# Prefix-pass rework: running suffix sum kept in PSUM, normalisation issued earlier, mixer weight loads staggered

A Trainium2 kernel in raw Bass for eight cores, reviewed for correctness before it was run.

## The reference

~~~python
import numpy as np
import jax
import jax.numpy as jnp
def _softmax(x, axis=-1):
    return jax.nn.softmax(x, axis=axis)
def _gelu(x):
    return jax.nn.gelu(x, approximate=True)
def _silu(x):
    return jax.nn.silu(x)
def _sigmoid(x):
    return jax.nn.sigmoid(x)
def _layernorm(x, axis=-1, eps=1e-5):
    m = jnp.mean(x, axis=axis, keepdims=True)
    v = jnp.var(x, axis=axis, keepdims=True)
    return (x - m) / jnp.sqrt(v + eps)
def _scatter_add(tgt, idx, src, axis=0):
    return tgt.at[idx].add(src)
def _segment_sum(src, seg, n):
    return jax.ops.segment_sum(src, seg, n)
kernel_name = 'mk_prb_d1_jaxref_1024_c77b11'
def setup_inputs(seed: int = 0):
    np.random.seed(seed)
    _w = jnp.asarray
    def _L0_attn_setup():
        import jax, jax.numpy as jnp
        import numpy as np
        B, T, D = (2, 2048, 1024)
        H, DK, DV, M = (4, 256, 256, 256)
        GATE_NORM = 8.0
        SCALE = 1.0
        EPS = 1e-05
        def _gsa(q, k, v, s, f, scale):
            Bb, Hh = (q.shape[1], q.shape[2])
            gk = jnp.exp(f)
            def step1(S, inp):
                qt, kt, st, gt = inp
                S = S * gt[..., None, :] + kt[..., :, None] * st[..., None, :]
                return (S, jnp.einsum('bhk,bhkm->bhm', qt * scale, S))
            S0k = jnp.zeros((Bb, Hh, DK, M), q.dtype)
            _, ok = jax.lax.scan(step1, S0k, (q, k, s, gk))
            qv = jax.nn.softmax(ok, axis=-1)
            def step2(S, inp):
                qt, st, vt, gt = inp
                S = S * gt[..., :, None] + st[..., :, None] * vt[..., None, :]
                return (S, jnp.einsum('bhm,bhmv->bhv', qt, S))
            S0v = jnp.zeros((Bb, Hh, M, DV), q.dtype)
            _, ov = jax.lax.scan(step2, S0v, (qv, s, v, gk))
            return ov
        key = jax.random.key(seed)
        ks = jax.random.split(key, 7)
        w = lambda k, shp: jax.random.normal(k, shp, dtype=jnp.float32) * 0.02
        return {'hidden_states': jax.random.normal(ks[0], (B, T, D), dtype=jnp.float32), 'Wq': w(ks[1], (H * DK, D)), 'Wk': w(ks[2], (H * DK, D)), 'Wv': w(ks[3], (H * DV, D)), 'Wf': w(ks[4], (H * M, D)), 'g_w': jnp.ones((H * DV,), dtype=jnp.float32), 'Wo': w(ks[5], (D, H * DV))}
    _L0_attn_in = _L0_attn_setup()
    def _L0_ffn_setup():
        import jax, jax.numpy as jnp
        import numpy as np
        HIDDEN = 1024
        INNER = 4096
        def _weight_quant(w):
            scale = 1.0 / jnp.clip(jnp.mean(jnp.abs(w)), 1e-05)
            wq = jnp.clip(jnp.round(w * scale), -1.0, 1.0) / scale
            return w + jax.lax.stop_gradient(wq - w)
        def _act_quant(x):
            scale = 127.0 / jnp.clip(jnp.max(jnp.abs(x), axis=-1, keepdims=True), 1e-05)
            xq = jnp.clip(jnp.round(x * scale), -128.0, 127.0) / scale
            return x + jax.lax.stop_gradient(xq - x)
        def _bitlinear(x, w):
            return jnp.einsum('bsi,oi->bso', _act_quant(x), _weight_quant(w))
        key = jax.random.key(seed)
        k0, k1, k2, k3 = jax.random.split(key, 4)
        x = jax.random.normal(k0, (4, 2048, HIDDEN), dtype=jnp.float32)
        w_gate = jax.random.normal(k1, (INNER, HIDDEN), dtype=jnp.float32) / np.sqrt(HIDDEN)
        w_up = jax.random.normal(k2, (INNER, HIDDEN), dtype=jnp.float32) / np.sqrt(HIDDEN)
        w_down = jax.random.normal(k3, (HIDDEN, INNER), dtype=jnp.float32) / np.sqrt(INNER)
        return {'x': x, 'w_gate': w_gate, 'w_up': w_up, 'w_down': w_down}
    _L0_ffn_in = _L0_ffn_setup()
    _d = {
        "L0_attn_hidden_states": _L0_attn_in["hidden_states"],
        "L0_attn_Wq": _L0_attn_in["Wq"],
        "L0_attn_Wk": _L0_attn_in["Wk"],
        "L0_attn_Wv": _L0_attn_in["Wv"],
        "L0_attn_Wf": _L0_attn_in["Wf"],
        "L0_attn_g_w": _L0_attn_in["g_w"],
        "L0_attn_Wo": _L0_attn_in["Wo"],
        "L0_ffn_w_gate": _L0_ffn_in["w_gate"],
        "L0_ffn_w_up": _L0_ffn_in["w_up"],
        "L0_ffn_w_down": _L0_ffn_in["w_down"],
    }
    _x0 = _d["L0_attn_hidden_states"]
    _d["L0_attn_hidden_states"] = jax.random.normal(jax.random.fold_in(jax.random.key(seed), 1), (4, 4096, 1024), dtype=_x0.dtype)
    del _x0
    return _d
def reference(L0_attn_hidden_states, L0_attn_Wq, L0_attn_Wk, L0_attn_Wv, L0_attn_Wf, L0_attn_g_w, L0_attn_Wo, L0_ffn_w_gate, L0_ffn_w_up, L0_ffn_w_down):
    def _L0_attn_ref(hidden_states, Wq, Wk, Wv, Wf, g_w, Wo):
        import jax, jax.numpy as jnp
        import numpy as np
        B, T, D = (2, 2048, 1024)
        H, DK, DV, M = (4, 256, 256, 256)
        GATE_NORM = 8.0
        SCALE = 1.0
        EPS = 1e-05
        def _gsa(q, k, v, s, f, scale):
            Bb, Hh = (q.shape[1], q.shape[2])
            gk = jnp.exp(f)
            def step1(S, inp):
                qt, kt, st, gt = inp
                S = S * gt[..., None, :] + kt[..., :, None] * st[..., None, :]
                return (S, jnp.einsum('bhk,bhkm->bhm', qt * scale, S))
            S0k = jnp.zeros((Bb, Hh, DK, M), q.dtype)
            _, ok = jax.lax.scan(step1, S0k, (q, k, s, gk))
            qv = jax.nn.softmax(ok, axis=-1)
            def step2(S, inp):
                qt, st, vt, gt = inp
                S = S * gt[..., :, None] + st[..., :, None] * vt[..., None, :]
                return (S, jnp.einsum('bhm,bhmv->bhv', qt, S))
            S0v = jnp.zeros((Bb, Hh, M, DV), q.dtype)
            _, ov = jax.lax.scan(step2, S0v, (qv, s, v, gk))
            return ov
        Bb, Tt, Dd = hidden_states.shape
        q = (hidden_states @ Wq.T).reshape(Bb, Tt, H, DK)
        k = (hidden_states @ Wk.T).reshape(Bb, Tt, H, DK)
        v = (hidden_states @ Wv.T).reshape(Bb, Tt, H, DV)
        f = (hidden_states @ Wf.T).reshape(Bb, Tt, H, M)
        q = jax.nn.silu(q)
        k = jax.nn.silu(k)
        v = jax.nn.silu(v)
        f = jax.nn.log_sigmoid(f) / GATE_NORM
        s = 1.0 - jnp.exp(f)
        tm = lambda x: jnp.transpose(x, (1, 0, 2, 3))
        ov = _gsa(tm(q), tm(k), tm(v), tm(s), tm(f), SCALE)
        o = jnp.transpose(ov, (1, 0, 2, 3)).reshape(Bb, Tt, H * DV)
        o = jax.nn.silu(o)
        o32 = o.astype(jnp.float32)
        rms = o32 * jax.lax.rsqrt(jnp.mean(o32 * o32, axis=-1, keepdims=True) + EPS)
        return (rms * g_w).astype(hidden_states.dtype) @ Wo.T
    def _L0_ffn_ref(x, w_gate, w_up, w_down):
        import jax, jax.numpy as jnp
        import numpy as np
        HIDDEN = 1024
        INNER = 4096
        def _weight_quant(w):
            scale = 1.0 / jnp.clip(jnp.mean(jnp.abs(w)), 1e-05)
            wq = jnp.clip(jnp.round(w * scale), -1.0, 1.0) / scale
            return w + jax.lax.stop_gradient(wq - w)
        def _act_quant(x):
            scale = 127.0 / jnp.clip(jnp.max(jnp.abs(x), axis=-1, keepdims=True), 1e-05)
            xq = jnp.clip(jnp.round(x * scale), -128.0, 127.0) / scale
            return x + jax.lax.stop_gradient(xq - x)
        def _bitlinear(x, w):
            return jnp.einsum('bsi,oi->bso', _act_quant(x), _weight_quant(w))
        gate = jax.nn.silu(_bitlinear(x, w_gate))
        up = _bitlinear(x, w_up)
        return _bitlinear(gate * up, w_down)
    x = L0_attn_hidden_states
    xn = _layernorm(x, axis=-1)
    x = x + _L0_attn_ref(xn, L0_attn_Wq, L0_attn_Wk, L0_attn_Wv, L0_attn_Wf, L0_attn_g_w, L0_attn_Wo) + _L0_ffn_ref(xn, L0_ffn_w_gate, L0_ffn_w_up, L0_ffn_w_down)
    return x
~~~

## The kernel before

This version passed the check below.

Parts that the change does not touch are left out, as marked.

~~~python
import numpy as np
from contextlib import ExitStack
import concourse.bass as bass
import concourse.mybir as mybir
from concourse.bass_utils import run_bass_kernel_spmd
F32 = mybir.dt.float32
F32R = mybir.dt.float32r
BF16 = mybir.dt.bfloat16
FP8 = mybir.dt.float8e4
I8 = mybir.dt.int8
AF = mybir.ActivationFunctionType
ALU = mybir.AluOpType
AXX = mybir.AxisListType.X
T = 4096
D = 1024
TOWN = 2048
NP = 16
NO = 16
INNER = 4096
class Lane:
    def __init__(self, key, sems):
        self.key = key
# ... lines 23 to 26 left out
    def waits(self, toks):
# ... lines 28 to 42 left out
        return sorted(need.items())
    def __call__(self, fn, *toks, mark=True):
        w = self.waits(toks)
        if mark:
            self.n += 1
        self.ops.append((w, fn, (self.key, 1) if mark else None))
        return (self.key, self.n) if mark else None
    def play(self, e):
        for w, fn, inc in self.ops:
# ... lines 52 to 58 left out
class Slot:
# ... lines 60 to 62 left out
    def go(self, lane, fn, *toks):
        w = lane.waits([*toks, (self.key, self.n) if self.n else None])
        self.n += 16
        lane.ops.append((w, fn, (self.key, 16)))
        return (self.key, self.n)
class Bank:
    def __init__(self, ap):
        self.ap = ap
        self.bf = ap.bitcast(BF16)
        self.freed = []
        self.busy = False
    def put(self, *toks):
        self.freed = list(toks)
        self.busy = False
class Ring:
    def __init__(self, banks):
        self.banks = banks
        self.i = 0
    def take(self):
        b = self.banks[self.i % len(self.banks)]
        self.i += 1
        assert not b.busy
        b.busy = True
        return b
def build_nc():
    nc = bass.Bass("TRN2", target_bir_lowering=False,
                   detect_race_conditions=False)
    def din(name, shape):
        return nc.dram_tensor(name, shape, F32, kind="ExternalInput").ap()
    ap_xp = din("xp", [TOWN, D])
    ap_xr = din("xr", [TOWN, D])
    ap_wq = din("wqT", [D, D])
    ap_wk = din("wkT", [D, D])
    ap_wv = din("wvT", [D, D])
    ap_wf = din("wfT", [D, D])
    ap_wo = din("woT", [D, D])
    ap_gw = din("gw", [128, 8])
# ... lines 100 to 102 left out
    ap_out = nc.dram_tensor("out", [TOWN, D], F32, kind="ExternalOutput").ap()
    d_gu = nc.dram_tensor("gu_s", [128, 8 * 2 * 8 * 512], FP8).ap()
    d_wd = nc.dram_tensor("wd_s", [128, 32 * 1024], FP8).ap()
    d_at = nc.dram_tensor("at_s", [TOWN, D], F32).ap()
    es = ExitStack()
    with es:
        keys = ["pe", "dv", "sc", "gp"]
        slots = {}
        for n in (["x0", "x1", "t0", "t1", "st0", "st1", "st2", "qs0", "qs1",
                   "a0", "a1", "o0", "o1", "o2", "o3", "y0", "y1", "wd", "gw"]
                  + ["mw%d" % i for i in range(4)]
                  + ["wl%d" % i for i in range(8)]):
            slots[n] = Slot(n)
            keys.append(n)
        sems = {k: es.enter_context(nc.semaphore("s_" + k)) for k in keys}
        pe, dv, sc, gp = (Lane(k, sems) for k in ("pe", "dv", "sc", "gp"))
        sp = Lane("sp", sems)
        cur = [16512]
        def at(name, cols, dt, off=None):
            size = {F32: 4, F32R: 4, BF16: 2, FP8: 1, I8: 1}[dt] * cols
            if off is None:
                off = cur[0]
                cur[0] += (size + 31) // 32 * 32
            return nc.alloc_sbuf_tensor_at(name, [128, cols], dt, offset=off).ap()
        identb = at("identb", 128, BF16)
        utb = at("utb", 128, BF16)
        UT = at("UT", 128, F32R)
        SL = at("SL", 128, F32R)
        ONE = at("ONE", 128, F32R)
        onesf = at("onesf", 128, F32)
        ones2 = at("ones2", 2, F32R)
        gwc = at("gwc", 8, F32)
        epsc = at("epsc", 1, F32)
        mr = at("mr", 32, F32)
        mra = at("mra", 8, F32)
        lnst = at("lnst", 24, F32)
        lnv = at("lnv", 4, F32)
        part = at("part", 64, F32)
        wsc = at("wsc", 12, F32)
        nmax = at("nmax", 4, F32)
        esum = at("esum", 4, F32)
        rinv = at("rinv", 4, F32)
        dcol = at("dcol", 16, F32)
        ssq = at("ssq", 4, F32)
        rrms = at("rrms", 2, F32)
        ccol = at("ccol", 40, F32)
        assert cur[0] <= 16512 + 3936
        W0 = 16512 + 3936
        WO0 = W0 + 65536
        LN0 = WO0 + 16384
        X0 = LN0 + 14336
        S0 = X0 + 69632
        ST0 = S0 + 24576
        assert ST0 + 18432 <= 229344
        wf = at("wf", 8192, BF16, W0)
        wk = at("wk", 8192, BF16, W0 + 16384)
        wv = at("wv", 8192, BF16, W0 + 32768)
        wq = at("wq", 8192, BF16, W0 + 49152)
        wgu = at("wgu", 65536, FP8, W0)
        wo = at("wo", 8192, BF16, WO0)
        xin = [at("xin%d" % i, 1024, F32, LN0 + i * 4096) for i in range(2)]
        xnb = [at("xnb0", 1024, BF16, LN0 + 8192),
               at("xnb1", 1024, BF16, X0 + 65536)]
        xnTb = [at("xnTb%d" % i, 1024, BF16, LN0 + 10240 + i * 2048) for i in range(2)]
        xnTa = at("xnTa", 16384, BF16, X0)
        wall = at("wall", 16384, BF16, X0 + 32768)
        kb2 = [at("kb2_%d" % i, 512, BF16, X0 + 65536 + i * 1024) for i in range(2)]
        vb2 = [at("vb2_%d" % i, 512, BF16, X0 + 67584 + i * 1024) for i in range(2)]
        a_e0 = [at("a_e0_%d" % i, 1024, F32, S0 + i * 4096) for i in range(2)]
        a_sp = [at("a_sp%d" % i, 1024, F32R, S0 + 8192 + i * 4096) for i in range(2)]
        a_acc = at("a_acc", 1024, F32R, S0 + 16384)
        a_ds = at("a_ds", 1024, F32, S0 + 20480)
        S1f = at("S1f", 2048, F32, S0)
        S2f = at("S2f", 2048, F32, S0 + 8192)
        S1b = at("S1b", 2048, BF16, S0 + 16384)
        S2b = at("S2b", 2048, BF16, S0 + 20480)
        bc = [X0]
        def bt(name, cols, dt):
            size = {F32: 4, F32R: 4, BF16: 2, FP8: 1, I8: 1}[dt] * cols
            off = bc[0]
            bc[0] += size
            assert bc[0] <= X0 + 69632
            return at(name, cols, dt, off)
        b_e = [bt("b_e%d" % i, 512, F32) for i in range(2)]
        b_sp = [bt("b_sp%d" % i, 1024, F32R) for i in range(2)]
        b_di = [bt("b_di%d" % i, 512, F32) for i in range(2)]
        b_ds = [bt("b_ds%d" % i, 512, F32) for i in range(2)]
        b_df = [bt("b_df%d" % i, 1024, F32) for i in range(2)]
        b_dr = bt("b_dr", 1024, F32)
        b_st = [bt("b_st%d" % i, 1024, BF16) for i in range(2)]
        b_w = [bt("b_w%d" % i, 1024, BF16) for i in range(2)]
        b_ok = bt("b_ok", 1024, F32)
        b_qt = bt("b_qt", 1024, BF16)
        b_at = bt("b_at", 512, BF16)
        b_kt = bt("b_kt", 2048, BF16)
# ... lines 198 to 210 left out
        qT = at("qT", 4096, BF16, X0 + 45056)
        sg = [at("sg%d" % i, 512, F32, S0 + i * 2048) for i in range(2)]
        xa = [at("xa%d" % i, 1024, F32, S0 + 4096 + i * 4096) for i in range(2)]
        ob = [at("ob%d" % i, 512, F32, S0 + 12288 + i * 2048) for i in range(4)]
        x8 = at("x8", 1024, I8, ST0 + 16384)
        gu = at("gu", 4096, F32, ST0)
        ps = nc.alloc_psum_tensor("ps", [128, 4096], F32).ap()
        banks = [Bank(ps[:, i * 512:(i + 1) * 512]) for i in range(8)]
        def mm(out, lhsT, rhs, start, stop, *toks, mark=False):
            return pe(lambda e: e.matmul(out=out, lhsT=lhsT, rhs=rhs, start=start,
                                         stop=stop, skip_group_check=True),
                      *toks, mark=mark)
        def tr(out, in_, *toks, mark=False):
            return pe(lambda e: e.transpose(out=out, in_=in_, identity=identb),
                      *toks, mark=mark)
        table = [None]
        def act(out, in_, func, *toks, **kw):
            want = {AF.Exp: "natural_log_exp_and_others",
                    AF.Ln: "natural_log_exp_and_others",
                    AF.Silu: "silu_and_others"}.get(func, table[0])
            if want != table[0]:
                table[0] = want
                sc(lambda e: e.preload_act_table_set(want), mark=False)
            return sc(lambda e: e.activation(out=out, in_=in_, func=func, **kw), *toks)
        def tt(lane, out, a, b, op, *toks):
            return lane(lambda e: e.tensor_tensor(out=out, in0=a, in1=b, op=op), *toks)
        def ts(lane, out, a, s1, op0, *toks, s2=None, op1=None):
# ... lines 238 to 240 left out
            return lane(lambda e: e.tensor_scalar(out=out, in0=a, scalar1=s1,
                                                  scalar2=s2, op0=op0, op1=op1), *toks)
        def stt(out, a, s, b, op0, op1, *toks, rev=False, accum=None):
            if accum is not None:
                return dv(lambda e: e.scalar_tensor_tensor(
                    out=out, in0=a, scalar=s, in1=b, op0=op0, op1=op1,
                    accum_out=accum), *toks)
            return dv(lambda e: e.scalar_tensor_tensor(
                out=out, in0=a, scalar=s, in1=b, op0=op0, op1=op1, reverse0=rev), *toks)
        def cp(lane, out, in_, *toks):
            return lane(lambda e: e.tensor_copy(out=out, in_=in_), *toks)
        def dma(slot, lane, out, in_, *toks):
            return slots[slot].go(lane, lambda e: e.dma_start(out=out, in_=in_), *toks)
        def dmaT(slot, out, in_, *toks):
            return slots[slot].go(
                sp, lambda e: e.dma_start(out=out, in_=in_, transpose=True), *toks)
        def v3(ap, b):
            return ap.rearrange("p (b f) -> p b f", b=b)
        k0 = gp(lambda e: e.memset(identb, 0.0))
        k1 = gp(lambda e: e.memset(onesf, 1.0))
        k2 = gp(lambda e: e.affine_select(out=identb, in_=identb,
                                          compare_op=ALU.not_equal, fill=1.0, base=0,
                                          pattern=[[-1, 128]], channel_multiplier=1), k0)
        scr = a_ds[:, 0:128]
        scr2 = a_ds[:, 128:256]
        k3 = gp(lambda e: e.affine_select(out=scr, in_=onesf, compare_op=ALU.is_gt,
                                          fill=0.0, base=0, pattern=[[-1, 128]],
                                          channel_multiplier=1), k1)
        c0 = cp(dv, SL, scr, k3)
        c1 = cp(dv, ONE, onesf)
        c2 = cp(dv, ones2, onesf[:, 0:2])
        c3 = ts(dv, scr2, scr, -1.0, ALU.mult, s2=1.0, op1=ALU.add)
        c4 = cp(dv, UT, scr2, c3)
        c5 = cp(dv, utb, scr2)
        c6 = dv(lambda e: e.memset(epsc, 1e-5))
        consts = [k2, c6]
        gw_t = dma("gw", sp, gwc, ap_gw)
        X = {}
        def ln_load(key, src, row, buf):
            X[key] = dict(b=buf)
            X[key]["x"] = dma("x%d" % buf, sp, xin[buf],
                              src[row * 128:(row + 1) * 128, :], xin_tok[buf])
        xin_tok = [None, None]
        xnb_tok = [None, None]
        st_tok = [None, None]
        def ln_stats(key, dst):
            d = X[key]
            b = d["b"]
            st = lnst[:, b * 12:b * 12 + 12]
            t0 = dv(lambda e: e.bn_stats(out=st[:, 0:6], in_=xin[b][:, 0:512]), d["x"],
                    st_tok[b])
            t1 = dv(lambda e: e.bn_stats(out=st[:, 6:12], in_=xin[b][:, 512:1024]))
            d["dst"] = dst
            d["st"] = dv(lambda e: e.bn_aggr(out=dst, in_=st), t1, t0)
            st_tok[b] = d["st"]
        def ln_rstd(key):
            d = X[key]
            b = d["b"]
            t = act(lnv[:, b:b + 1], d["dst"][:, 1:2], AF.Ln, d["st"], c6, bias=epsc)
            d["rs"] = act(d["dst"][:, 1:2], lnv[:, b:b + 1], AF.Exp, t, scale=-0.5)
        def ln_apply(key, nb, dstT, slot, *toks):
            d = X[key]
            b = d["b"]
            t = ts(dv, xnb[nb], xin[b], d["dst"][:, 0:1], ALU.subtract, d["rs"],
                   xnb_tok[nb], s2=d["dst"][:, 1:2], op1=ALU.mult)
            xin_tok[b] = t
            d["xnT"] = dmaT(slot, v3(dstT, 8), v3(xnb[nb], 8), t, *toks)
            xnb_tok[nb] = d["xnT"]
        stg_tok = [None] * 3
# ... lines 310 to 315 left out
        def tile_src(m, j):
            if m == 2:
                return ap_wd[j * 128:(j + 1) * 128, :]
            a = ap_wg if m == 0 else ap_wu
            g, kc = j // 8, j % 8
            return a[kc * 128:(kc + 1) * 128, g * 1024:(g + 1) * 1024]
# ... lines 322 to 333 left out
        def bg_load():
# ... lines 335 to 337 left out
            kind, m, j = jobs[k]
            src = ap_wo[j * 128:(j + 1) * 128, :] if kind == "wo" else tile_src(m, j)
            loads.append(dma("st%d" % (k % 3), sp, stg[k % 3], src, stg_tok[k % 3]))
        def job_wo(j, b, t):
            stg_tok[b] = ts(dv, wo[:, j * 1024:(j + 1) * 1024], stg[b], gwc[:, j:j + 1],
                            ALU.mult, t, gw_t)
            wo_t.append(stg_tok[b])
        def job_sum(m, j, b, t):
            pc = part[:, (m % 2) * 32 + j:(m % 2) * 32 + j + 1]
            if bg_on[0] == "dv" or (bg_on[0] == "mix" and j % 2 == 0):
                tk = dv(lambda e: e.tensor_reduce(out=pc, in_=stg[b], axis=AXX,
                                                  op=ALU.add,
                                                  apply_absolute_value=True),
                        t, part_tok[m % 2])
            else:
                tk = act(stg[b], stg[b], AF.Abs, t, part_tok[m % 2], accum_out=pc)
            stg_tok[b] = tk
            sums_t[m].append(tk)
        sums_t = {0: [], 1: [], 2: []}
        bg_on = ["dv"]
        misc = [None]
        def job_scale(m):
# ... lines 360 to 364 left out
            bk = misc[0].take()
            p = mm(bk.ap[:, 0:1], onesf, tot, True, True, t, k1, bk.freed, mark=True)
            mean = wsc[:, m:m + 1]
            t = ts(dv, mean, bk.ap[:, 0:1], 1.0 / (INNER * D), ALU.mult, p,
                   s2=1e-5, op1=ALU.max)
            bk.put(t)
            wsc_t[m] = dv(lambda e: e.reciprocal(out=wsc[:, 4 + m:5 + m], in_=mean), t)
        def job_quant(m, j, b, t):
            q = bgn["q"] % 2
            bgn["q"] += 1
            tk = ts(dv, stI[q], stg[b], wsc[:, 4 + m:5 + m], ALU.mult, t, wsc_t[m],
                    stI_tok[q])
            stg_tok[b] = tk
            tp = ts(gp, stB[q], stI[q], 1.0, ALU.min, tk, stB_tok[q],
                    s2=-1.0, op1=ALU.max)
            stI_tok[q] = tp
            src = stB[q] if m == 2 else stB[q].rearrange("p (s f) -> p s f", s=2)
            tkn = dma("qs%d" % q, gp, tile_dst(m, j), src, tp)
            stB_tok[q] = tkn
            store_t[m].append(tkn)
        def bg(n):
            for _ in range(n):
                k = bgn["job"]
                if k == len(jobs):
                    return
                bgn["job"] += 1
                kind, m, j = jobs[k]
                if kind == "wo":
                    job_wo(j, k % 3, loads[k])
                elif kind == "sum":
                    job_sum(m, j, k % 3, loads[k])
                    if j == 31:
                        job_scale(m)
                else:
                    job_quant(m, j, k % 3, loads[k])
                bg_load()
        mw = []
        for i, (dst, src) in enumerate(((wf, ap_wf), (wk, ap_wk), (wv, ap_wv),
                                        (wq, ap_wq))):
            mw.append(dma("mw%d" % i, gp, v3(dst, 8),
                          src.rearrange("(k p) f -> p k f", p=128)))
        wf_t, wk_t, wv_t, wq_t = mw
        def xnTc(c):
            return xnTa[:, c * 1024:(c + 1) * 1024]
        pairF = [(banks[0], banks[1], ps[:, 0:1024]), (banks[2], banks[3], ps[:, 1024:2048])]
        pairS = [(banks[4], banks[5], ps[:, 2048:3072]), (banks[6], banks[7], ps[:, 3072:4096])]
        pf_tok = [None, None]
        sf_tok = [None, None]
        e0_tok = [None, None]
        sp_tok = [None, None]
        A = {}
        w_t = {}
        misc[0] = None
        def a_ln(i):
            dst = mra[:, (i % 4) * 2:(i % 4) * 2 + 2]
            ln_stats(("p", i), dst)
        for i in range(4):
            if i < 2:
                ln_load(("p", i), ap_xp, 15 - i, i % 2)
        for i in range(2):
            a_ln(i)
            ln_rstd(("p", i))
            ln_apply(("p", i), i % 2, xnTc(15 - i), "t%d" % (i % 2))
            ln_load(("p", i + 2), ap_xp, 15 - (i + 2), i % 2)
        acc_t = None
        ds_free = None
        for i in range(NP + 1):
            if i < NP:
                c = 15 - i
                a = A[i] = {}
                pr = pairF[i % 2]
                for h in range(2):
                    for kc in range(8):
                        p = mm(pr[h].ap, xnTc(c)[:, kc * 128:(kc + 1) * 128],
                               wf[:, kc * 1024 + h * 512:kc * 1024 + (h + 1) * 512],
                               kc == 0, kc == 7, X[("p", i)]["xnT"], wf_t,
                               pf_tok[i % 2], mark=(kc == 7 and h == 1))
                b = i % 2
                t = act(a_e0[b], pr[2], AF.Exp, p, e0_tok[b], scale=-1.0)
                pf_tok[b] = t
                a["sp"] = act(a_sp[b], a_e0[b], AF.Ln, t, sp_tok[b], bias=1.0)
                if i + 2 < NP:
                    a_ln(i + 2)
                    ln_rstd(("p", i + 2))
            if i >= 1:
                j = i - 1
                a = A[j]
                b = j % 2
                pr = pairS[b]
                for h in range(2):
                    hs = slice(h * 512, (h + 1) * 512)
                    p = mm(pr[h].ap, SL, a_sp[b][:, hs], True, j == 0, a["sp"], c0,
                           sf_tok[b], mark=True)
                    if j > 0:
                        p = mm(pr[h].ap, ONE, a_acc[:, hs], False, True, acc_t, c1,
                               mark=True)
                ps_t = p
                if j == 0:
                    acc_t = cp(gp, a_acc, a_sp[b], a["sp"])
                else:
                    acc_t = tt(gp, a_acc, a_acc, a_sp[b], ALU.add, ps_t, acc_t)
                t = act(a_ds, pr[2], AF.Exp, ps_t, ds_free, scale=-0.125)
                sf_tok[b] = t
                e1 = act(a_e0[b], a_sp[b], AF.Exp, scale=-0.125)
                sp_tok[b] = [ps_t, acc_t, e1]
                w_t[j] = stt(wall[:, (15 - j) * 1024:(16 - j) * 1024], a_e0[b], 1.0, a_ds,
                             ALU.subtract, ALU.mult, t, e1, rev=True)
                ds_free = w_t[j]
                e0_tok[b] = w_t[j]
            if i + 2 < NP:
                ln_apply(("p", i + 2), i % 2, xnTc(15 - (i + 2)), "t%d" % (i % 2))
                if i + 4 < NP:
                    ln_load(("p", i + 4), ap_xp, 15 - (i + 4), i % 2)
                elif i + 4 < NP + 2:
                    ln_load(("o", i + 4 - NP), ap_xr, i + 4 - NP, i % 2)
            if i >= 1:
                bg(1)
            if i == 0:
                bg_load()
                bg_load()
                bg_load()
        for c in range(2):
            ln_stats(("o", c), mr[:, 2 * c:2 * c + 2])
            ln_rstd(("o", c))
            ln_apply(("o", c), 0, xnTb[c], "t%d" % c)
            ln_load(("o", c + 2), ap_xr, c + 2, c)
        for b in range(2):
            banks[b].put(pf_tok[0])
            banks[2 + b].put(pf_tok[1])
            banks[4 + b].put(sf_tok[0])
            banks[6 + b].put(sf_tok[1])
        ringP = Ring(banks[0:4])
        misc[0] = ringP
        bg_on[0] = "mix"
        k2_tok = [xnb_tok[1], xnb_tok[1]]
        v2_tok = [xnb_tok[1], xnb_tok[1]]
        xT_tok = None
        S1_t = [[None, None] for _ in range(2)]
        n = 0
        s_free = [banks[4 + h].freed for h in range(4)]
        last_w = w_t[NP - 1]
        for q in range(2):
            kv = {}
            for i in range(NP + 1):
                if i < NP:
                    c = 15 - i
                    res = []
                    for wt, wtok, buf, tok in ((wk, wk_t, kb2, k2_tok),
                                               (wv, wv_t, vb2, v2_tok)):
                        bk = ringP.take()
                        for kc in range(8):
                            p = mm(bk.ap, xnTc(c)[:, kc * 128:(kc + 1) * 128],
                                   wt[:, kc * 1024 + q * 512:kc * 1024 + (q + 1) * 512],
                                   kc == 0, kc == 7, wtok, bk.freed, mark=(kc == 7))
                        t = act(buf[i % 2], bk.ap, AF.Silu, p, tok[i % 2])
                        bk.put(t)
                        res.append(t)
                    kv[i] = res
                if i >= 1:
# ... lines 524 to 527 left out
                    for h in range(2):
                        o = banks[4 + h].ap
                        for dk in range(2):
                            p1 = mm(o[:, dk * 256:(dk + 1) * 256],
                                    kb2[b][:, h * 256 + dk * 128:h * 256 + (dk + 1) * 128],
                                    wc[:, h * 256:(h + 1) * 256], j == 0 and dk == 0,
                                    j == NP - 1, kv[j], w_t[j], s_free[h],
                                    mark=(h == 1 and dk == 1))
                    k2_tok[b] = p1
                    for h in range(2):
                        o = banks[6 + h].ap
                        for mh in range(2):
                            p2 = mm(o[:, mh * 256:(mh + 1) * 256],
                                    wc[:, h * 256 + mh * 128:h * 256 + (mh + 1) * 128],
                                    vb2[b][:, h * 256:(h + 1) * 256], j == 0 and mh == 0,
                                    j == NP - 1, s_free[2 + h],
                                    mark=(h == 1 and mh == 1))
                    v2_tok[b] = p2
                    if i < NP or q == 0:
                        bg(2)
            fin = []
            for h in range(2):
                hh = 2 * q + h
                hs = slice(hh * 512, (hh + 1) * 512)
                t = act(S1f[:, hs], banks[4 + h].ap, AF.Copy, p2, last_w, acc_t)
                s_free[h] = [t]
                fin.append((t, cp(gp, S1b[:, hs], S1f[:, hs], t)))
                t = cp(dv, S2f[:, hs], banks[6 + h].ap, p2, last_w)
                s_free[2 + h] = [t]
                fin.append((t, cp(gp, S2b[:, hs], S2f[:, hs], t)))
            S1_t[q] = fin
        A2_done = p2
        for h in range(4):
            banks[4 + h].put(*s_free[h])
        bg_on[0] = "sc"
        RP = Ring(banks[0:3])
        RC = Ring([banks[3], banks[4], banks[5]])
        RU = Ring([banks[6]])
        RM = Ring([banks[7]])
        misc[0] = RM
        B = [dict() for _ in range(NO + 2)]
        s1f_t = [S1_t[h // 2][(h % 2) * 2][0] for h in range(4)]
        s1b_t = [S1_t[h // 2][(h % 2) * 2][1] for h in range(4)]
        s2f_t = [S1_t[h // 2][(h % 2) * 2 + 1][0] for h in range(4)]
        s2b_t = [S1_t[h // 2][(h % 2) * 2 + 1][1] for h in range(4)]
        s1g_t = [None] * 4
        U = {}
        def hsl(h):
            return slice(h * 512, (h + 1) * 512)
        def own_stats(c):
            ln_stats(("o", c), mr[:, 2 * c:2 * c + 2])
        def own_apply(c):
            ln_apply(("o", c), 0, xnTb[c % 2], "t%d" % (c % 2),
                     B[c - 2].get("proj") if c >= 2 else A2_done)
        def own_load(c):
            ln_load(("o", c), ap_xr, c, c % 2)
        def proj(c, bk, wt, wtok, h, toks=()):
            xT = xnTb[c % 2]
            for kc in range(8):
                p = mm(bk.ap, xT[:, kc * 128:(kc + 1) * 128],
                       wt[:, kc * 1024 + h * 512:kc * 1024 + (h + 1) * 512],
                       kc == 0, kc == 7, X[("o", c)]["xnT"], wtok, bk.freed, *toks,
                       mark=(kc == 7))
            return p
        def F_(c, h):
            d = B[c]
            bk = RP.take()
            p = proj(c, bk, wf, wf_t, h)
            u = U.get(("e", h))
            t = act(b_e[h], bk.ap, AF.Exp, p, u, A2_done, scale=-1.0)
            bk.put(t)
            s = c % 2
            d["sp%d" % h] = act(b_sp[s][:, hsl(h)], b_e[h], AF.Ln, t,
                                U.get(("sp", s, h)), bias=1.0)
        def GS_pe(c, h):
            d = B[c]
# ... lines 604 to 606 left out
            d["g%d" % h] = g
            d["pg%d" % h] = mm(g.ap, UT, spv, True, True, d["sp%d" % h], c4, g.freed,
                               mark=True)
            u = RP.take()
            d["s%d" % h] = u
            d["ps%d" % h] = mm(u.ap, SL, spv, True, True, u.freed, mark=True)
            m = RM.take()
            d["m%d" % h] = m
            for j in range(4):
                p = mm(m.ap[:, 2 * j:2 * j + 2], spv[:, j * 128:(j + 1) * 128], ones2,
                       True, True, m.freed, c2, mark=(j == 3))
            d["pm%d" % h] = p
        def GS_el(c, h):
            d = B[c]
            s = c % 2
            e1 = act(b_e[h], b_sp[s][:, hsl(h)], AF.Exp, d["sp%d" % h], scale=-0.125)
            U[("sp", s, h)] = [e1, d["pm%d" % h]]
            g = d["g%d" % h]
            t1 = act(b_di[h], g.ap, AF.Exp, d["pg%d" % h], U.get(("di", h)), scale=0.125)
            t2 = act(b_df[s][:, hsl(h)], g.ap, AF.Exp, U.get(("df", s, h)), scale=-0.125)
            g.put(t1, t2)
            d["df%d" % h] = t2
            u = d["s%d" % h]
            t3 = act(b_ds[h], u.ap, AF.Exp, d["ps%d" % h], U.get(("ds", h)), scale=-0.125)
            u.put(t3)
            m = d["m%d" % h]
            dc = dcol[:, s * 8 + h * 4:s * 8 + h * 4 + 4]
            d["dc%d" % h] = act(
                dc, m.ap[:, 0:8].rearrange("p (j two) -> p j two", two=2)[:, :, 0],
                AF.Exp, d["pm%d" % h], U.get(("dc", s, h)), scale=-0.125)
            m.put(d["dc%d" % h])
            d["st%d" % h] = stt(b_st[s][:, hsl(h)], b_e[h], 1.0, b_di[h], ALU.subtract,
                                ALU.mult, e1, t1, U.get(("st", s, h)), rev=True)
            U[("di", h)] = d["st%d" % h]
            d["w%d" % h] = stt(b_w[s][:, hsl(h)], b_e[h], 1.0, b_ds[h], ALU.subtract,
                               ALU.mult, t3, U.get(("w", s, h)), rev=True)
            U[("e", h)] = d["w%d" % h]
            dr = tt(gp, b_dr[:, hsl(h)], b_df[s][:, hsl(h)], b_ds[h], ALU.mult, t2, t3,
                    U.get(("dr", h)))
            d["dr%d" % h] = dr
            U[("ds", h)] = [d["w%d" % h], dr]
        def drep_mul(c, h):
            d = B[c]
            dr = b_dr[:, h * 256:(h + 1) * 256].unsqueeze(1).to_broadcast([128, 2, 256])
            s1 = v3(S1f[:, hsl(h)], 2)
            s1g_t[h] = tt(gp, s1, s1, dr, ALU.mult, d["dr%d" % (h // 2)], s1f_t[h],
                          s1b_t[h])
            U[("dr", h // 2)] = [s1g_t[h], U.get(("drx", h // 2))]
            U[("drx", h // 2)] = s1g_t[h]
        def Q_(c, h):
# ... lines 657 to 659 left out
            for j in range(4):
                col = h * 512 + j * 128
                for kc in range(8):
                    p = mm(bk.ap[:, j * 128:(j + 1) * 128],
                           wq[:, kc * 1024 + col:kc * 1024 + col + 128],
                           xT[:, kc * 128:(kc + 1) * 128], kc == 0, kc == 7,
                           X[("o", c)]["xnT"], wq_t, bk.freed, mark=(kc == 7 and j == 3))
            t = act(b_QT[:, hsl(h)], bk.ap, AF.Silu, p, U.get(("QT", h)))
            bk.put(t)
            d["Q%d" % h] = t
        def K_(c, h):
            d = B[c]
            bk = RP.take()
            p = proj(c, bk, wk, wk_t, h)
            t = act(b_K[:, hsl(h)], bk.ap, AF.Silu, p, U.get(("K", h)))
            bk.put(t)
            d["K%d" % h] = t
        def V_(c, h):
            d = B[c]
            bk = RP.take()
            p = proj(c, bk, wv, wv_t, h)
            d["proj"] = p
            t = act(b_V[:, hsl(h)], bk.ap, AF.Silu, p, U.get(("V", h)))
            bk.put(t)
            d["V%d" % h] = t
        def KT_(c, h):
# ... lines 686 to 696 left out
            U[("trs", s, h)] = p
            t = cp(dv, b_kt[:, h * 1024:(h + 1) * 1024], bk.bf, p, U.get(("kt", h)))
            bk.put(t)
            d["kt%d" % h] = t
        def kt(h, j):
# ... lines 702 to 706 left out
        def AT_(c):
            d = B[c]
            bk = RC.take()
            for h in range(4):
                for j in range(2):
                    o = h * 256 + j * 128
                    p = mm(bk.ap[:, h * 128:(h + 1) * 128], kt(h, j), b_QT[:, o:o + 128],
                           j == 0, j == 1, d["kt%d" % (h // 2)], d["Q%d" % (h // 2)],
                           bk.freed, mark=(h == 3 and j == 1))
            t = tt(dv, v3(b_at, 4), v3(bk.ap, 4),
                   utb.unsqueeze(1).to_broadcast([128, 4, 128]), ALU.mult, p,
                   U.get("at"))
            bk.put(t)
            d["at"] = t
        def ok_pe(c, g):
# ... lines 722 to 724 left out
            for hh in range(2):
                h = 2 * g + hh
                o = bk.ap[:, hh * 256:(hh + 1) * 256]
                mm(o, b_at[:, h * 128:(h + 1) * 128], b_st[s][:, h * 256:(h + 1) * 256],
                   True, False, d["at"], bk.freed, d["st%d" % g])
                for j in range(2):
                    p = mm(o, b_QT[:, h * 256 + j * 128:h * 256 + (j + 1) * 128],
                           S1b[:, h * 512 + j * 256:h * 512 + (j + 1) * 256],
                           False, j == 1, s1b_t[h], mark=(hh == 1 and j == 1))
            U[("QT", g)] = p
            U["at"] = p
# ... lines 736 to 739 left out
        def ok_dv(c, g):
# ... lines 741 to 743 left out
            okv = b_ok[:, hsl(g)]
            t = tt(dv, okv, bk.ap, b_df[s][:, hsl(g)], ALU.mult, d["okp%d" % g],
                   d["df%d" % g], U.get(("ok", g)))
            bk.put(t)
            nm = nmax[:, 2 * g:2 * g + 2]
            t = dv(lambda e: e.tensor_reduce(out=nm, in_=v3(okv, 2), axis=AXX,
                                             op=ALU.max, negate=True), t,
                   U.get(("nm", g)))
            d["nm%d" % g] = t
        def ok_ex(c, g):
            d = B[c]
            r = []
            for hh in range(2):
                h = 2 * g + hh
                okv = b_ok[:, h * 256:(h + 1) * 256]
                r.append(act(okv, okv, AF.Exp, d["nm%d" % g], U.get(("es", g)),
                             bias=nmax[:, h:h + 1], accum_out=esum[:, h:h + 1]))
            U[("nm", g)] = r[-1]
            d["ex%d" % g] = r
        def qt_dv(c, g):
# ... lines 764 to 770 left out
            for hh in range(2):
                h = 2 * g + hh
                q = slice(h * 256, (h + 1) * 256)
                r.append(stt(b_qt[:, q], b_ok[:, q], rinv[:, h:h + 1], b_df[s][:, q],
                             ALU.mult, ALU.mult, t, U.get(("qt", g))))
            d["qt%d" % g] = r
# ... lines 777 to 916 left out
        RG = Ring([banks[0], banks[1], banks[2], banks[6]])
        RT = Ring([banks[3], banks[4]])
        RD = Ring([banks[5], banks[7]])
        C = [dict() for _ in range(NO)]
        V = {}
# ... lines 922 to 1210 left out
        ends = [V[("ob", o)] for o in range(4)]
        sp.ops.append((sp.waits(ends), None, None))
        block = es.enter_context(nc.Block())
        @block.tensor
# ... lines 1215 to 1229 left out
_NC_CACHE = {}
# ... lines 1231 to 1263 left out
~~~

## The change

The prefix pass needs, for each 128-row tile, the sum of softplus values over all later rows. The running total now stays in one PSUM bank pair: each trip adds the upper-triangle product of the previous tile (`UT`), completing its column sum, then the strict-lower product of the current tile (`SL`). This removes `a_acc`, `ONE` and the GpSimd adds, and frees banks 6 and 7. LayerNorm work is issued one tile earlier, and the `wk`, `wv` and `wq` loads and background jobs start later so that the first tiles get DMA bandwidth.

~~~diff
--- before.py
+++ after.py
@@ -127,9 +127,8 @@
         identb = at("identb", 128, BF16)
         utb = at("utb", 128, BF16)
         UT = at("UT", 128, F32R)
         SL = at("SL", 128, F32R)
-        ONE = at("ONE", 128, F32R)
         onesf = at("onesf", 128, F32)
         ones2 = at("ones2", 2, F32R)
         gwc = at("gwc", 8, F32)
         epsc = at("epsc", 1, F32)
@@ -169,9 +168,8 @@
         kb2 = [at("kb2_%d" % i, 512, BF16, X0 + 65536 + i * 1024) for i in range(2)]
         vb2 = [at("vb2_%d" % i, 512, BF16, X0 + 67584 + i * 1024) for i in range(2)]
         a_e0 = [at("a_e0_%d" % i, 1024, F32, S0 + i * 4096) for i in range(2)]
         a_sp = [at("a_sp%d" % i, 1024, F32R, S0 + 8192 + i * 4096) for i in range(2)]
-        a_acc = at("a_acc", 1024, F32R, S0 + 16384)
         a_ds = at("a_ds", 1024, F32, S0 + 20480)
         S1f = at("S1f", 2048, F32, S0)
         S2f = at("S2f", 2048, F32, S0 + 8192)
         S1b = at("S1b", 2048, BF16, S0 + 16384)
@@ -266,9 +264,8 @@
         k3 = gp(lambda e: e.affine_select(out=scr, in_=onesf, compare_op=ALU.is_gt,
                                           fill=0.0, base=0, pattern=[[-1, 128]],
                                           channel_multiplier=1), k1)
         c0 = cp(dv, SL, scr, k3)
-        c1 = cp(dv, ONE, onesf)
         c2 = cp(dv, ones2, onesf[:, 0:2])
         c3 = ts(dv, scr2, scr, -1.0, ALU.mult, s2=1.0, op1=ALU.add)
         c4 = cp(dv, UT, scr2, c3)
         c5 = cp(dv, utb, scr2)
@@ -397,43 +394,51 @@
                         job_scale(m)
                 else:
                     job_quant(m, j, k % 3, loads[k])
                 bg_load()
-        mw = []
-        for i, (dst, src) in enumerate(((wf, ap_wf), (wk, ap_wk), (wv, ap_wv),
-                                        (wq, ap_wq))):
-            mw.append(dma("mw%d" % i, gp, v3(dst, 8),
-                          src.rearrange("(k p) f -> p k f", p=128)))
-        wf_t, wk_t, wv_t, wq_t = mw
+        def mixer_weight(i, dst, src, *toks):
+            return dma("mw%d" % i, gp, v3(dst, 8),
+                       src.rearrange("(k p) f -> p k f", p=128), *toks)
+        wf_t = mixer_weight(0, wf, ap_wf)
         def xnTc(c):
             return xnTa[:, c * 1024:(c + 1) * 1024]
         pairF = [(banks[0], banks[1], ps[:, 0:1024]), (banks[2], banks[3], ps[:, 1024:2048])]
-        pairS = [(banks[4], banks[5], ps[:, 2048:3072]), (banks[6], banks[7], ps[:, 3072:4096])]
+        pairS = [(banks[4], banks[5], ps[:, 2048:3072])]
         pf_tok = [None, None]
-        sf_tok = [None, None]
         e0_tok = [None, None]
         sp_tok = [None, None]
         A = {}
         w_t = {}
         misc[0] = None
-        def a_ln(i):
-            dst = mra[:, (i % 4) * 2:(i % 4) * 2 + 2]
-            ln_stats(("p", i), dst)
-        for i in range(4):
-            if i < 2:
-                ln_load(("p", i), ap_xp, 15 - i, i % 2)
+        def a_stats(i):
+            if i < NP:
+                ln_stats(("p", i), mra[:, (i % 4) * 2:(i % 4) * 2 + 2])
+        def a_apply(i):
+            if i < NP:
+                ln_apply(("p", i), i % 2, xnTc(15 - i), "t%d" % (i % 2))
+            if i + 2 < NP:
+                ln_load(("p", i + 2), ap_xp, 15 - (i + 2), i % 2)
+            elif i < NP:
+                ln_load(("o", i + 2 - NP), ap_xr, i + 2 - NP, i % 2)
+        def a_rstd(i):
+            if i < NP:
+                ln_rstd(("p", i))
         for i in range(2):
-            a_ln(i)
-            ln_rstd(("p", i))
-            ln_apply(("p", i), i % 2, xnTc(15 - i), "t%d" % (i % 2))
-            ln_load(("p", i + 2), ap_xp, 15 - (i + 2), i % 2)
-        acc_t = None
+            ln_load(("p", i), ap_xp, 15 - i, i % 2)
+        for i in range(2):
+            a_stats(i)
+            a_rstd(i)
+            a_apply(i)
+        a_stats(2)
+        a_rstd(2)
         ds_free = None
+        ds_t = None
         for i in range(NP + 1):
             if i < NP:
                 c = 15 - i
                 a = A[i] = {}
                 pr = pairF[i % 2]
+                a_apply(i + 2)
                 for h in range(2):
                     for kc in range(8):
                         p = mm(pr[h].ap, xnTc(c)[:, kc * 128:(kc + 1) * 128],
                                wf[:, kc * 1024 + h * 512:kc * 1024 + (h + 1) * 512],
@@ -442,45 +447,39 @@
                 b = i % 2
                 t = act(a_e0[b], pr[2], AF.Exp, p, e0_tok[b], scale=-1.0)
                 pf_tok[b] = t
                 a["sp"] = act(a_sp[b], a_e0[b], AF.Ln, t, sp_tok[b], bias=1.0)
-                if i + 2 < NP:
-                    a_ln(i + 2)
-                    ln_rstd(("p", i + 2))
+                if i + 3 < NP:
+                    a_stats(i + 3)
+                    a_rstd(i + 3)
+                if i == 2:
+                    wk_t = mixer_weight(1, wk, ap_wk, p)
+                if i == 5:
+                    wv_t = mixer_weight(2, wv, ap_wv, p)
+                if i == 9:
+                    wq_t = mixer_weight(3, wq, ap_wq, p)
             if i >= 1:
                 j = i - 1
-                a = A[j]
                 b = j % 2
-                pr = pairS[b]
+                pr = pairS[0]
+                sp_j = A[j]["sp"]
                 for h in range(2):
                     hs = slice(h * 512, (h + 1) * 512)
-                    p = mm(pr[h].ap, SL, a_sp[b][:, hs], True, j == 0, a["sp"], c0,
-                           sf_tok[b], mark=True)
                     if j > 0:
-                        p = mm(pr[h].ap, ONE, a_acc[:, hs], False, True, acc_t, c1,
-                               mark=True)
-                ps_t = p
-                if j == 0:
-                    acc_t = cp(gp, a_acc, a_sp[b], a["sp"])
-                else:
-                    acc_t = tt(gp, a_acc, a_acc, a_sp[b], ALU.add, ps_t, acc_t)
-                t = act(a_ds, pr[2], AF.Exp, ps_t, ds_free, scale=-0.125)
-                sf_tok[b] = t
-                e1 = act(a_e0[b], a_sp[b], AF.Exp, scale=-0.125)
-                sp_tok[b] = [ps_t, acc_t, e1]
+                        mm(pr[h].ap, UT, a_sp[1 - b][:, hs], False, False, ds_t, c4)
+                    p = mm(pr[h].ap, SL, a_sp[b][:, hs], j == 0, j == NP - 1, sp_j, c0,
+                           mark=True)
+                if j > 0:
+                    sp_tok[1 - b] = [p, e1]
+                e1 = act(a_e0[b], a_sp[b], AF.Exp, sp_j, scale=-0.125)
+                ds_t = act(a_ds, pr[2], AF.Exp, p, ds_free, scale=-0.125)
                 w_t[j] = stt(wall[:, (15 - j) * 1024:(16 - j) * 1024], a_e0[b], 1.0, a_ds,
-                             ALU.subtract, ALU.mult, t, e1, rev=True)
+                             ALU.subtract, ALU.mult, ds_t, e1, rev=True)
                 ds_free = w_t[j]
                 e0_tok[b] = w_t[j]
-            if i + 2 < NP:
-                ln_apply(("p", i + 2), i % 2, xnTc(15 - (i + 2)), "t%d" % (i % 2))
-                if i + 4 < NP:
-                    ln_load(("p", i + 4), ap_xp, 15 - (i + 4), i % 2)
-                elif i + 4 < NP + 2:
-                    ln_load(("o", i + 4 - NP), ap_xr, i + 4 - NP, i % 2)
-            if i >= 1:
+            if i >= 3:
                 bg(1)
-            if i == 0:
+            if i == 2:
                 bg_load()
                 bg_load()
                 bg_load()
         for c in range(2):
@@ -490,10 +489,10 @@
             ln_load(("o", c + 2), ap_xr, c + 2, c)
         for b in range(2):
             banks[b].put(pf_tok[0])
             banks[2 + b].put(pf_tok[1])
-            banks[4 + b].put(sf_tok[0])
-            banks[6 + b].put(sf_tok[1])
+            banks[4 + b].put(ds_t)
+            banks[6 + b].put()
         ringP = Ring(banks[0:4])
         misc[0] = ringP
         bg_on[0] = "mix"
         k2_tok = [xnb_tok[1], xnb_tok[1]]
@@ -548,9 +547,9 @@
             fin = []
             for h in range(2):
                 hh = 2 * q + h
                 hs = slice(hh * 512, (hh + 1) * 512)
-                t = act(S1f[:, hs], banks[4 + h].ap, AF.Copy, p2, last_w, acc_t)
+                t = act(S1f[:, hs], banks[4 + h].ap, AF.Copy, p2, last_w)
                 s_free[h] = [t]
                 fin.append((t, cp(gp, S1b[:, hs], S1f[:, hs], t)))
                 t = cp(dv, S2f[:, hs], banks[6 + h].ap, p2, last_w)
                 s_free[2 + h] = [t]
~~~

## The check

The check is the build for the chip, then a run in the instruction-level simulator with its race detector on. The run must end, and the outputs must be finite and agree with the reference within bounds. The ways it can end:

A. it passes
B. a data race: two accesses to the same memory (SBUF, PSUM or DRAM) that nothing orders, a PSUM bank conflict among them
C. a semaphore race: a wait that different increments can meet, or an increment or clear that is not ordered with a wait and can change what the wait sees
D. deadlock or hang: instructions wait on each other for ever, whether the build finds the cycle, the simulator stops, or the run times out
E. NaN or inf turns up in an output or on the way
F. wrong values: finite, but they differ from the reference by more than the check allows
G. a read of memory that was never written or still holds another tile's data, or an access out of bounds
H. the build refuses the kernel: no space, an operand or instruction that the hardware rules do not allow, or a check of the builder such as low-precision accumulation
I. the chip stops the program with an error

## The review, before the run

**Algebra.** `scr` is 1 where p > f, and `scr2 = 1 - scr`, so `SL + UT` is all ones. After trip j the bank holds the full sums of tiles 0..j-1 plus `SL`·sp_j, which is the old `SL`·sp + `ONE`·acc. `start` is set only at j == 0, one group per bank, so no other group clears its bits.

**PSUM banks 4 and 5.** PE writes and ScalarE reads through `ds_t = act(a_ds, pr[2], AF.Exp, p, ...)`. The next trip's first write waits on `ds_t`, so accesses alternate. Reading before `stop` is new. The Trainium skill's PSUM page allows a synchronised read in mid-group, and the matmuls pass `skip_group_check=True`. A2 gets `banks[4 + b].put(ds_t)`. Banks 6 and 7 have no phase-A user, so the empty `put()` is right.

**a_sp, two buffers: the place of least trust.** Loop trip i first emits the front half for tile i, then the sum half for j = i-1.
- The front half writes `a_sp[i%2]` with `a["sp"] = act(a_sp[b], a_e0[b], AF.Ln, t, sp_tok[b], bias=1.0)`.
- The sum half reads `a_sp[b]` (tile i-1) and now also `a_sp[1 - b]`, meant to be tile i-2. Since 1-b = (j-1)%2 = i%2, this is the buffer that the same trip's Ln has already been told to overwrite with tile i.

The old code read only tile j here; its earlier history was in `a_acc`, so two buffers sufficed. The new code needs three live tiles: i, i-1 and i-2.

The tokens do not cover it. At i = 2, `sp_tok[0]` is still None, because trip 1 has j = 0 and skips `sp_tok[1 - b] = [p, e1]`.
- Ln(2) waits on Exp(2), which waits on the projection matmul of tile 2 and on `w_t[0]`. That orders it after `SL`(0) and e1(0), but not after `UT` on `a_sp[0]`, which PE issues after that projection.
- `UT` waits on `ds_t` of j = 0 and `c4`. That ScalarE count precedes Exp(2) and Ln(2).
- Neither access is ordered before the other.

From i = 4, `sp_tok[i%2]` was set at trip i-2 and names the `UT` of tile i-4. The token protecting tile i-2 is stored only after trip i's Ln has been emitted. The gap recurs for i = 2..15.

Timing may hide it. The ScalarE page of the Trainium skill gives about 1.04 µs for a 1024-column ACTIVATE with immediates, so Exp(i) may let PE read the old tile before Ln lands. Finite, correct numbers are therefore possible, but a race detector looks for an ordering and finds none. Adding the missing wait is not enough under this emission order: a third buffer, or `UT` issued before the front half's Ln, is needed.

**Other checks.**
- `a_e0`: e1 waits on `sp_j`, the Ln that read the buffer. The next Exp waits on `e0_tok`. Safe.
- `a_ds`: `ds_free` orders the multiply before the next Exp. Safe.
- LayerNorm: `a_stats(i+3)` follows the load from `a_apply(i+1)`, emitted one trip earlier. `mra` has four slots for at most two live tiles. `xin_tok` and `xnb_tok` are kept. Own tiles 0 and 1 are loaded by `a_apply(14)` and `a_apply(15)`. Safe.
- Mixer weights: the delayed loads wait on a PE token already due; `wk` and `wv` are first read in A2 through `wk_t` and `wv_t`, and `wq` later through `wq_t`. No cycle.
- `S1f` no longer waits on `acc_t`; the GpSimd reads of `a_sp` are gone, and `last_w` follows the final e1 and `ds_t`. Safe.
- Background jobs: 14 calls instead of 16 in phase A. A later `job_scale` moves by two calls and could meet a busy `RM` bank in omitted lines; a small build risk.
- Numerics: fp32 accumulation of 16 tiles in PSUM is no worse than the fp32r accumulator.

Chances: A 4%, B 85%, C 1%, D 1%, E 1%, F 4%, G 1%, H 3%, I 0%.

Forecast: B.

## The result

The version failed with a data race.

~~~text
RaceCondition: Single-core race (core 0)
WRITE(a_sp0_84) without proper synchronization with prior op READ(a_sp0_84) which is PE instruction #51, but this WRITE is only synchronized with PE instructions through #50.
Prior Instruction I-200 :  PE Matmult out=[dt.float32@ps_set+2048:[[4096, 128], [1, 512]]] in=[dt.float32r@a_sp0_84_set:[[1024, 128], [1, 512]], dt.float32r@UT_45_set:[[128, 128], [1, 128]]] start_tensor_calc=False stop_tensor_calc=False tile_size=(128, 128) tile_position=(0, 0) 
Current Instruction I-12884 : ACT Activation out=[dt.float32r@a_sp0_84_set:[[1024, 128], [1, 1024]]] in=[dt.float32@a_e0_0_82_set:[[1024, 128], [1, 1024]], 1, 1, 0] func=ActivationFunctionType.Ln  update:S[s_sc]++1
~~~

## The repair

A later version passed the same check. Against the failing version:

~~~diff
--- before.py
+++ after.py
@@ -162,19 +162,19 @@
         xin = [at("xin%d" % i, 1024, F32, LN0 + i * 4096) for i in range(2)]
         xnb = [at("xnb0", 1024, BF16, LN0 + 8192),
                at("xnb1", 1024, BF16, X0 + 65536)]
         xnTb = [at("xnTb%d" % i, 1024, BF16, LN0 + 10240 + i * 2048) for i in range(2)]
         xnTa = at("xnTa", 16384, BF16, X0)
         wall = at("wall", 16384, BF16, X0 + 32768)
         kb2 = [at("kb2_%d" % i, 512, BF16, X0 + 65536 + i * 1024) for i in range(2)]
         vb2 = [at("vb2_%d" % i, 512, BF16, X0 + 67584 + i * 1024) for i in range(2)]
         a_e0 = [at("a_e0_%d" % i, 1024, F32, S0 + i * 4096) for i in range(2)]
-        a_sp = [at("a_sp%d" % i, 1024, F32R, S0 + 8192 + i * 4096) for i in range(2)]
+        a_sp = [at("a_sp%d" % i, 1024, F32R, S0 + 8192 + i * 4096) for i in range(3)]
         a_ds = at("a_ds", 1024, F32, S0 + 20480)
         S1f = at("S1f", 2048, F32, S0)
         S2f = at("S2f", 2048, F32, S0 + 8192)
         S1b = at("S1b", 2048, BF16, S0 + 16384)
         S2b = at("S2b", 2048, BF16, S0 + 20480)
         bc = [X0]
         def bt(name, cols, dt):
             size = {F32: 4, F32R: 4, BF16: 2, FP8: 1, I8: 1}[dt] * cols
             off = bc[0]
@@ -399,19 +399,19 @@
             return dma("mw%d" % i, gp, v3(dst, 8),
                        src.rearrange("(k p) f -> p k f", p=128), *toks)
         wf_t = mixer_weight(0, wf, ap_wf)
         def xnTc(c):
             return xnTa[:, c * 1024:(c + 1) * 1024]
         pairF = [(banks[0], banks[1], ps[:, 0:1024]), (banks[2], banks[3], ps[:, 1024:2048])]
         pairS = [(banks[4], banks[5], ps[:, 2048:3072])]
         pf_tok = [None, None]
         e0_tok = [None, None]
-        sp_tok = [None, None]
+        sp_tok = [None, None, None]
         A = {}
         w_t = {}
         misc[0] = None
         def a_stats(i):
             if i < NP:
                 ln_stats(("p", i), mra[:, (i % 4) * 2:(i % 4) * 2 + 2])
         def a_apply(i):
             if i < NP:
                 ln_apply(("p", i), i % 2, xnTc(15 - i), "t%d" % (i % 2))
@@ -441,42 +441,43 @@
                 for h in range(2):
                     for kc in range(8):
                         p = mm(pr[h].ap, xnTc(c)[:, kc * 128:(kc + 1) * 128],
                                wf[:, kc * 1024 + h * 512:kc * 1024 + (h + 1) * 512],
                                kc == 0, kc == 7, X[("p", i)]["xnT"], wf_t,
                                pf_tok[i % 2], mark=(kc == 7 and h == 1))
                 b = i % 2
                 t = act(a_e0[b], pr[2], AF.Exp, p, e0_tok[b], scale=-1.0)
                 pf_tok[b] = t
-                a["sp"] = act(a_sp[b], a_e0[b], AF.Ln, t, sp_tok[b], bias=1.0)
+                a["sp"] = act(a_sp[i % 3], a_e0[b], AF.Ln, t, sp_tok[i % 3],
+                              bias=1.0)
                 if i + 3 < NP:
                     a_stats(i + 3)
                     a_rstd(i + 3)
                 if i == 2:
                     wk_t = mixer_weight(1, wk, ap_wk, p)
                 if i == 5:
                     wv_t = mixer_weight(2, wv, ap_wv, p)
                 if i == 9:
                     wq_t = mixer_weight(3, wq, ap_wq, p)
             if i >= 1:
                 j = i - 1
                 b = j % 2
                 pr = pairS[0]
                 sp_j = A[j]["sp"]
                 for h in range(2):
                     hs = slice(h * 512, (h + 1) * 512)
                     if j > 0:
-                        mm(pr[h].ap, UT, a_sp[1 - b][:, hs], False, False, ds_t, c4)
-                    p = mm(pr[h].ap, SL, a_sp[b][:, hs], j == 0, j == NP - 1, sp_j, c0,
+                        mm(pr[h].ap, UT, a_sp[(j - 1) % 3][:, hs], False, False, ds_t, c4)
+                    p = mm(pr[h].ap, SL, a_sp[j % 3][:, hs], j == 0, j == NP - 1, sp_j, c0,
                            mark=True)
                 if j > 0:
-                    sp_tok[1 - b] = [p, e1]
-                e1 = act(a_e0[b], a_sp[b], AF.Exp, sp_j, scale=-0.125)
+                    sp_tok[(j - 1) % 3] = [p, e1]
+                e1 = act(a_e0[b], a_sp[j % 3], AF.Exp, sp_j, scale=-0.125)
                 ds_t = act(a_ds, pr[2], AF.Exp, p, ds_free, scale=-0.125)
                 w_t[j] = stt(wall[:, (15 - j) * 1024:(16 - j) * 1024], a_e0[b], 1.0, a_ds,
                              ALU.subtract, ALU.mult, ds_t, e1, rev=True)
                 ds_free = w_t[j]
                 e0_tok[b] = w_t[j]
             if i >= 3:
                 bg(1)
             if i == 2:
                 bg_load()
~~~

## Which parts matter

Each of these was run through the same check:

- only the part of the repair at lines 450 to 450 (from `a["sp"] = act(a_sp[b], a_e0[b], AF.Ln, t, sp_tok[b], bias=1.0)`) of the failing version: was refused by the build ("IndexError: list index out of range /   line 1256, in kernel: nc = _get_nc() /   line 1233, in _get_nc: _NC_CACHE["nc"] = build_nc()")
- only the part of the repair at lines 468 to 473 (from `mm(pr[h].ap, UT, a_sp[1 - b][:, hs], False, False, ds_t, c4)`) of the failing version: was refused by the build ("IndexError: list index out of range /   line 1255, in kernel: nc = _get_nc() /   line 1232, in _get_nc: _NC_CACHE["nc"] = build_nc()")
- the repair without its part at lines 171 to 171 (from `a_sp = [at("a_sp%d" % i, 1024, F32R, S0 + 8192 + i * 4096) for i in ra`) of the failing version: was refused by the build ("IndexError: list index out of range /   line 1256, in kernel: nc = _get_nc() /   line 1233, in _get_nc: _NC_CACHE["nc"] = build_nc()")
- the repair without its part at lines 408 to 408 (from `sp_tok = [None, None]`) of the failing version: was refused by the build ("IndexError: list index out of range /   line 1256, in kernel: nc = _get_nc() /   line 1233, in _get_nc: _NC_CACHE["nc"] = build_nc()")
- only the part of the repair at lines 171 to 171 (from `a_sp = [at("a_sp%d" % i, 1024, F32R, S0 + 8192 + i * 4096) for i in ra`) of the failing version: failed with a data race, as before
- only the part of the repair at lines 408 to 408 (from `sp_tok = [None, None]`) of the failing version: failed with a data race, as before

## Why

**The fault.** The change drops `a_acc` and lets PE read the previous tile's softplus directly:

`mm(pr[h].ap, UT, a_sp[1 - b][:, hs], False, False, ds_t, c4)`

The tile's life now runs from its own trip i to the sum half of trip i+2, so three tiles are live at once. `a_sp` still had two buffers. In trip i, `1 - b` equals (j-1)%2 = i%2. That is the buffer the same trip's front half has already given to

`a["sp"] = act(a_sp[b], a_e0[b], AF.Ln, t, sp_tok[b], bias=1.0)`

**Counting to the message.** Take one PE instruction per `mm` call.

- Trip 0 issues 16 projection matmuls, #1 to #16.
- Trip 1 issues 16 more, then two `SL` matmuls for j = 0 with no `UT`, ending at #34.
- Trip 2 issues its projection as #35 to #50. Only the last is marked, and it becomes `p`.
- Still in trip 2, j = 1 and `1 - b` is 0. The `UT` matmul for h = 0 is #51. It reads `a_sp[0]` and writes bank 4, at `ps_set+2048`, with start and stop both False. The message prints exactly this.

The writer is the Ln of tile 2. It waits on `t`, the Exp that waits on `p`, which is PE #50. `sp_tok[0]` is still None, because its first store, `sp_tok[1 - b] = [p, e1]` with j = 1, comes in the sum half of trip 2, after this Ln is emitted. So the write is ordered "through #50" and the read is #51. The `UT` waits on `ds_t` of j = 0, which precedes Exp(2) and Ln(2) on ScalarE, so the read is not ordered after the write either.

By the code the gap continues up to trip 15. At i = 3 `sp_tok[1]` is None as well, since trip 1 has j = 0 and skips that store. From i = 4 the token found in `sp_tok[i%2]` was stored in trip i-2 and covers the `UT` of tile i-4, while the tile about to be overwritten is i-2. The tool stopped at the first case.

**What removes it.** With three buffers, Ln(i) writes slot i%3, last held by tile i-3. The last PE reader of that tile is the `UT` of trip i-1, where j = i-2. The same trip stores `sp_tok[(j - 1) % 3] = [p, e1]` into slot i%3. Here `p` is the marked `SL` after both `UT` matmuls, and `e1` is still the earlier trip's Exp, which read tile i-3. The token therefore exists before Ln(i) is emitted. At i = 2 slot 2 has no earlier tile and needs no token. This cures the race, because every reuse now waits for its reader. The third buffer takes the 4096 bytes at S0 + 16384 that `a_acc` left free.

**What the runs decide.** A third buffer alone, or a third token slot alone, raced as before, since the indices still used two. The four refused subsets ended in a Python IndexError over a list too short. They show that the hunks depend on each other, and say nothing about ordering. The repair without line 450, or without lines 468 to 473, was not run.

**Unconnected.** The earlier normalisation, the staggered `mixer_weight` loads, the later `bg` calls, the freed banks 6 and 7 and the dropped `acc_t` wait all remain in the passing version.

**Not settled.** No run shows whether the failing version's values would have been right, or whether issuing `UT` before the front half's Ln would pass with two buffers.

## On a chip

It is a real hazard, not only the checker's objection: the Trainium skill's architecture overview says engines run in parallel unless a semaphore orders them, and by the code none orders the Ln after the `UT` read. If the Ln lands first, a newer tile's softplus is added in place of the older one and stays in the running sum, finite but wrong. How often timing would let that happen is not measured; one Exp stands between the projection and the Ln.

## The review in hindsight

The review was right. The deciding step was to work out that `1 - b` equals i%2, the buffer the same trip's front half overwrites, and then to see that `sp_tok[0]` is None at i = 2. It named the very pair of accesses the tool printed, the Ln of tile 2 against `UT` on `a_sp[0]`, and the boundary at the projection matmul, which is #50.

Its reason for that None does not hold: the store skipped at j = 0 would have gone to `sp_tok[1]`, and the first store to `sp_tok[0]` comes in trip 2, after the Ln. The repair still skips the store at j = 0.

One other sentence is loose: "Adding the missing wait is not enough under this emission order". A wait would order the two accesses without a cycle, since trip 2's `UT` and `SL` need only `ds_t` of j = 0, Ln(1) and constants, all ahead of Ln(2). The obstacle is that the token has not been handed out when the Ln is emitted. By the code each of the two remedies it offered also needs the Ln to be ordered after the last `UT` read of the tile it replaces; the third buffer, with its token slots and indices, is the one that was run.

The small build risk it kept for the two moved background jobs is closed, because the passing version keeps that schedule.

## What to carry to other kernels

When a change replaces an accumulator copy with a later read of the original tile, count again how many tiles are live and compare that with the buffers. Then, for each reuse, check that the token guarding the write was stored before the write is emitted and covers the last reader, on each engine, of the tile being replaced. Walk the first two or three trips by hand, because a token that is stored after the write it should guard is still None at the first reuse and stale at later ones. Change buffers, token slots and the indices into them together: here a third buffer alone still raced.
